# A change to a kernel

A Trainium2 kernel in Tile for eight cores. Each change is traced through the code before it is run; then its result is given, and at the end why.

## The inputs

From the reference program:

~~~python
kernel_name = 'mk_prb_d1_jaxref_r8_56cd9b'
~~~

The reference program's inputs, by name, type and shape, before any split over the cores:

~~~text
L0_attn_query: bfloat16 [16, 512, 128]
L0_attn_W_qkv: bfloat16 [384, 128]
L0_attn_b_qkv: bfloat16 [384]
L0_attn_W_out: bfloat16 [128, 128]
L0_attn_b_out: bfloat16 [128]
L0_attn_quantum_weights: bfloat16 [4, 8, 8]
L0_attn_photonic_phases: bfloat16 [16, 128]
L0_attn_entanglement_gates: bfloat16 [3, 8, 4]
L0_attn_superposition_logits: bfloat16 [4]
L0_ffn_Wg: bfloat16 [128, 8]
L0_ffn_W1: bfloat16 [8, 128, 512]
L0_ffn_b1: bfloat16 [8, 512]
L0_ffn_W2: bfloat16 [8, 512, 128]
L0_ffn_b2: bfloat16 [8, 128]
~~~

## The kernel

This version passes the check below. Lines that stand in the diff are not repeated here, as marked.

~~~python
import math
import concourse.bass as bass
import concourse.tile as tile
from concourse import mybir
from concourse.masks import make_identity
F32 = mybir.dt.float32
BF16 = mybir.dt.bfloat16
U16 = mybir.dt.uint16
I32 = mybir.dt.int32
AF = mybir.ActivationFunctionType
OP = mybir.AluOpType
AX = mybir.AxisListType
PI = math.pi
def input_shard_spec():
    return {"L0_attn_query": (("core_a", "core_b", "hbm"), None, None)}
def kernel(tc: tile.TileContext, ins: dict, outs: list) -> None:
    nc = tc.nc
    v, s, g, t, sy = nc.vector, nc.scalar, nc.gpsimd, nc.tensor, nc.sync
    ins = {k: h[:] for k, h in ins.items()}
    x = ins["L0_attn_query"].flatten_outer_dims()
    out = outs[0][:].flatten_outer_dims()
# ... lines 22 to 61 stand in the diff
        sl = C([128, 4], BF16, "sl")
        sy.dma_start(out=sl[:], in_=ins["L0_attn_superposition_logits"].partition_broadcast(128))
        wout = C([128, 128], BF16, "wout")
# ... lines 65 to 72 stand in the diff
        v.tensor_copy(idb[:], idf[:])
        ones = C([1, 128], BF16, "ones")
        g.memset(ones[:], 1.0)
        qbd = C([128, 2, 4, 8, 128], BF16, "qbd")
        g.memset(qbd[:].rearrange("p a b c d -> p (a b c d)").bitcast(F32), 0.0)
        mq = C([128, 8], F32, "mq")
        v.tensor_reduce(out=mq[:], in_=idf[:].rearrange("p (h q j) -> p q h j", h=2, q=8), axis=AX.XY, op=OP.add)
        md = C([128, 8], F32, "md")
        v.tensor_reduce(out=md[:], in_=idf[:].rearrange("p (q d) -> p q d", q=8), axis=AX.X, op=OP.add)
        def rsqrt(dst, a, n, its=2):
            yy = wk.tile([128, n], F32, name="yy", tag="yy%d" % n, bufs=1)
            v.tensor_scalar(dst.bitcast(I32), a.bitcast(I32), 1, None, OP.logical_shift_right)
            v.tensor_scalar(dst.bitcast(I32), dst.bitcast(I32), -1.0, 1597463007.0, OP.mult, OP.add)
            for _ in range(its):
                v.tensor_tensor(yy[:], dst, dst, OP.mult)
# ... lines 88 to 151 stand in the diff
        hp2 = C([128, 3, 7], F32, "hp2")
        v.tensor_scalar_mul(hp2[:], gt[:, :, 0:7, 1], 0.5)
        ht2 = C([128, 3, 7], F32, "ht2")
        v.tensor_scalar_mul(ht2[:], gt[:, :, 0:7, 0], 0.5)
        dl = C([128, 2, 6], F32, "dl")
        v.tensor_tensor(dl[:], hp2[:, 0:2, 1:7], hp2[:, 1:3, 0:6], OP.subtract)
        for c in range(2):
            ph_c = -c * PI / 2
            v.tensor_scalar(ang[:, c * 7:c * 7 + 7], hp2[:, 0, :], -1.0, ph_c, OP.mult, OP.add)
            a7 = ang[:, 14:18].rearrange("p (k c) -> p k c", c=2)
            v.tensor_scalar(a7[:, :, c], hp2[:, 1:3, 6], -1.0, ph_c, OP.mult, OP.add)
            v.memset(ang[:, 18 + c:19 + c], ph_c)
            ad = ang[:, 20:44].rearrange("p (k c h) -> p k c h", k=2, c=2)
            v.tensor_scalar_add(ad[:, :, c, :], dl[:], ph_c)
            al = ang[:, 44:86].rearrange("p (c k i) -> p c k i", c=2, k=3)
            v.tensor_scalar_add(al[:, c], ht2[:], -(1 - 2 * c) * PI / 4)
        v.tensor_scalar(ang[:, 0:20], ang[:, 0:20], phf[:], None, OP.add)
        v.tensor_scalar_mul(ang[:, 86:87], phf[:], 2.0)
        v.tensor_scalar_add(ang[:, 87:91], qwt[:, :, 0], -PI / 2)
        rr = C([128, 91], F32, "rr")
        v.tensor_scalar_add(ang[:], ang[:], PI / 2)
        MG = 12582912.0
        v.tensor_scalar(rr[:], ang[:], 1.0 / (2 * PI), MG, OP.mult, OP.add)
        v.tensor_scalar_add(rr[:], rr[:], -MG)
        v.scalar_tensor_tensor(ang[:], rr[:], -2 * PI, ang[:], OP.mult, OP.add)
        PIF = 3.1415925
# ... lines 178 to 183 stand in the diff
        v.tensor_tensor(le0[:], lam[:, :, 0, :], T[:, 0:14].rearrange("p (c i) -> p c i", c=2), OP.mult)
        Td = T[:, 20:44].rearrange("p (k c h) -> p k c h", k=2, c=2)
        nsd = C([128, 2, 6], F32, "nsd")
        v.tensor_scalar_mul(nsd[:], Td[:, :, 1, :], -1.0)
# ... lines 188 to 193 stand in the diff
                g.tensor_scalar(dg[:, k, 0, h, :], idb[:], Td[:, k, 0, h:h + 1], 1.0, OP.mult, OP.mult)
                g.tensor_scalar(dg[:, k, 1, h, :], idb[:], Td[:, k, 1, h:h + 1], 1.0, OP.mult, OP.mult)
                g.tensor_scalar(dg[:, k, 2, h, :], idb[:], nsd[:, k, h:h + 1], 1.0, OP.mult, OP.mult)
        dg7 = C([128, 4, 128], BF16, "dg7")
        for j in range(4):
            g.tensor_scalar(dg7[:, j, :], idb[:], T[:, 14 + j:15 + j], 1.0, OP.mult, OP.mult)
        gps = ap.tile([128, 8, 8], F32, name="gps", tag="a")
        for q in range(8):
            t.matmul(gps[:, q, :], xT32[:, q * 128:q * 128 + 128], wg[:], start=True, stop=True)
        gs = C([128, 8, 8], F32, "gs")
        v.tensor_copy(gs[:], gps[:])
        m1 = C([128, 8], F32, "m1")
        m2 = C([128, 8], F32, "m2")
        v.tensor_reduce(out=m1[:], in_=gs[:], axis=AX.X, op=OP.max)
        eq = C([128, 8, 8], F32, "eq")
        v.tensor_tensor(eq[:], gs[:], m1[:].unsqueeze(2).to_broadcast([128, 8, 8]), OP.is_equal)
        v.scalar_tensor_tensor(gs[:], eq[:], -1e30, gs[:], OP.mult, OP.add)
        v.tensor_reduce(out=m2[:], in_=gs[:], axis=AX.X, op=OP.max)
        eq2 = C([128, 8, 8], F32, "eq2")
        v.tensor_tensor(eq2[:], gs[:], m2[:].unsqueeze(2).to_broadcast([128, 8, 8]), OP.is_equal)
        v.tensor_tensor(m1[:], m1[:], m2[:], OP.subtract)
        s.activation(m1[:], m1[:], AF.Tanh, scale=0.5)
# ... lines 216 to 230 stand in the diff
            xp2 = ap.tile([128, 4, 2, 128], BF16, name="xp2", tag="a")
            for h4 in range(4):
                h = hh * 4 + h4
                for w in range(2):
                    t.transpose(xp2[:, h4, w, :], qk16[:, w * 8 + h].rearrange("p g d -> p (g d)"), idb[:])
            v.tensor_copy(X[:, hh * 4:hh * 4 + 4], xp2[:])
            n = 4 - hh
            s.activation(X2[:, hh * 4:hh * 4 + n, :], xp2[:, 0:n].rearrange("p a b c -> p a (b c)"), AF.Square)
        Y3 = C([128, 2, 3, 8, 128], BF16, "Y3")
        Xf = X[:].rearrange("p h w q -> p h (w q)")
        F = wk.tile([128, 2, 7, 256], BF16, name="F", bufs=1)
        Y = wk.tile([128, 2, 7, 256], BF16, name="Y")
        for h0, h1 in ((0, 4), (4, 7)):
            for c in range(2):
                for i in range(h0, h1):
                    (v, g)[c].tensor_scalar(F[:, c, i, :], X2[:, i, :], le0[:, c, i:i + 1], T[:, c * 7 + i:c * 7 + i + 1],
# ... lines 247 to 252 stand in the diff
            F = wk.tile([128, 2, 7, 256], BF16, name="F", bufs=1)
            for h0, h1 in ((0, 4), (4, 7)):
                s.activation(S2[:, :, h0:h1, :].rearrange("p c h n -> p c (h n)"),
                             Y[:, :, h0:h1, :].rearrange("p c h n -> p c (h n)"), AF.Square)
                v.tensor_tensor(ct[:, h0:h1], S2[:, 0, h0:h1], S2[:, 1, h0:h1], OP.add)
                for c in range(2):
                    for i in range(h0, h1):
                        (v, g)[c].tensor_scalar(F[:, c, i, :], ct[:, i, :], lam[:, c, k + 1, i:i + 1], 1.0, OP.mult, OP.add)
            Yn = wk.tile([128, 2, 7, 256], BF16, name="Y") if k == 0 else None
            def put(c, i0, n, z):
                if k == 0:
                    v.tensor_tensor(Yn[:, c, i0:i0 + n, :], F[:, c, i0:i0 + n, :], z, OP.mult)
                else:
                    for w in range(2):
                        v.tensor_tensor(Y3[:, w, c, i0:i0 + n, :], F[:, c, i0:i0 + n, w * 128:w * 128 + 128],
                                        z[:, :, w * 128:w * 128 + 128], OP.mult)
            for i0 in (0, 2, 4):
                for c in range(2):
                    z = ap.tile([128, 2, 256], F32, name="z", tag="a")
                    for ii in range(2):
                        h = i0 + ii
                        t.matmul(z[:, ii, :], dg[:, k, c, h, :], Y[:, 0, h + 1, :], start=True, stop=False)
                        t.matmul(z[:, ii, :], dg[:, k, 2 if c == 0 else 0, h, :], Y[:, 1, h + 1, :], start=False, stop=True)
                    put(c, i0, 2, z[:])
            z = ap.tile([128, 2, 256], F32, name="z", tag="a")
            for c in range(2):
                t.matmul(z[:, c, :], dg7[:, k * 2 + c, :], Xf[:, 7, :], start=True, stop=True)
            if k == 0:
                v.tensor_tensor(Yn[:, :, 6, :], F[:, :, 6, :], z[:], OP.mult)
            else:
                for w in range(2):
                    v.tensor_tensor(Y3[:, w, 0:2, 6, :], F[:, :, 6, w * 128:w * 128 + 128],
                                    z[:, :, w * 128:w * 128 + 128], OP.mult)
            Y = Yn
        for w in range(2):
            for c in range(2):
                v.tensor_scalar(Y3[:, w, c, 7, :], X[:, 7, w, :], T[:, 18 + c:19 + c], None, OP.mult)
# ... lines 290 to 322 stand in the diff
            t.transpose(vp[:, h, :], vs[:, h].rearrange("p g d -> p (g d)"), idb[:])
        vpr = vp[:].rearrange("p j (q x hf) -> p hf x q j", q=8, hf=2)
        for hf in range(2):
            s.copy(VL[:, :, hf], vpr[:, hf])
        VT = C([128, 8, 128], BF16, "VT", "Q4")
# ... lines 328 to 334 stand in the diff
                            OP.mult, OP.mult)
        wor = C([128, 8, 128], BF16, "wor")
        wor8 = C([128, 8, 8, 16], BF16, "wor8")
        v.tensor_copy(wor8[:], wout[:].rearrange("o (i d) -> o i d", d=16).unsqueeze(2).to_broadcast([128, 8, 8, 16]))
        for hh in range(2):
            wops = ap.tile([128, 4, 128], F32, name="wops", tag="a")
            for i4 in range(4):
# ... lines 342 to 347 stand in the diff
        v.tensor_scalar(sup[:], sl[:], slm[:], None, OP.subtract)
        e6 = C([128, 4], F32, "e6")
# ... lines 350 to 380 stand in the diff
            if sb == 0:
                s.activation(sup[:], sup[:], AF.Exp)
                v.tensor_reduce(out=sm[:], in_=sup[:], axis=AX.X, op=OP.add)
                v.reciprocal(sm[:], sm[:])
                v.tensor_scalar(sup[:], sup[:], sm[:], None, OP.mult)
# ... lines 386 to 398 stand in the diff
                for gh in range(2):
                    t.transpose(wp[:, c, gh, :], w16[:, c, gh, :], idb[:])
                v.tensor_scalar(wT[:, c], wp[:, c], sup[:, c:c + 1], None, OP.mult)
            Wb = wk.tile([128, 4, 4, 2, 64], BF16, name="Wb", tag=("F", "S2")[sb], bufs=1)
            for th in range(2):
                wvs = [ap.tile([128, 4, 2, 8, 8], F32, name="wv%d" % hf, tag="a") for hf in range(2)]
                for t2 in range(2):
                    for gg in range(8):
                        for hf in range(2):
                            lo = hf * 64
                            tt = th * 2 + t2
                            o = tt * 32 + (gg % 4) * 8
                            t.matmul(wvs[hf][:, :, t2, gg, :],
                                     Vb[lo:lo + 64, (sb * 4 + tt) * 8 + gg].rearrange("p a b -> p (a b)"),
# ... lines 413 to 421 stand in the diff
                v.tensor_scalar(amb[:, c], amb[:, c], e6[:, c:c + 1], sup[:, c:c + 1], OP.max, OP.min)
# ... lines 423 to 461 stand in the diff
                cc.wait_inc(cc.sems[n], 16, acquire=[ev[n][:]])
                sy.dma_start(out=outr[:, :, n * 4:n * 4 + 4, :], in_=ev[n][:].rearrange("r k (q c) -> r k q c", q=4))
~~~

## The check

Each version is built for the chip and then run in the instruction-level simulator with its race detector on. The run must end, and the outputs must be finite and agree with the reference within bounds. A version can fail by a data race, a semaphore race, a deadlock, NaN or inf, wrong values, a read of memory that it has not written, or a refusal by the build. The simulator fills memory that was never written with NaN and refuses most reads of bytes that still belong to an earlier tile. Tile gives a tile its slot at its first write; tiles of one tag take their slots in the order in which the code first writes them, while other ready work may be reordered; a deadlock over slots is found when the kernel is built.

## Change 1, to the kernel above

~~~diff
--- before.py
+++ after.py
@@ -22,40 +22,40 @@
     with (
         tc.tile_pool(name="con", bufs=1) as con,
         tc.tile_pool(name="wk", bufs=2) as wk,
-        tc.tile_pool(name="hp", bufs=3, space=bass.MemoryType.PSUM) as hp,
-        tc.tile_pool(name="fp", bufs=1, space=bass.MemoryType.PSUM) as fp,
+        tc.tile_pool(name="hp", bufs=2, space=bass.MemoryType.PSUM) as hp,
+        tc.tile_pool(name="fp", bufs=2, space=bass.MemoryType.PSUM) as fp,
         tc.tile_pool(name="ap", bufs=4, space=bass.MemoryType.PSUM) as ap,
     ):
         def C(shape, dt, name, tag=None):
             return con.tile(shape, dt, name=name, tag=tag or name)
-        xa = C([128, 8, 128], BF16, "xa")
-        xv = x.rearrange("(X g q) c -> q X g c", X=16, g=8)
-        for q in range(8):
-            (sy if q % 2 == 0 else s).dma_start(out=xa[q * 16:q * 16 + 16], in_=xv[q])
-        wqkv = C([128, 3, 128], BF16, "wqkv")
-        sy.dma_start(out=wqkv[:], in_=ins["L0_attn_W_qkv"].rearrange("(k p) c -> p k c", p=128))
+        xr = C([128, 8, 128], BF16, "xr")
+        xv = x.rearrange("(r q) c -> r q c", q=8)
+        for k in range(4):
+            (sy if k % 2 == 0 else s).dma_start(out=xr[k * 32:k * 32 + 32], in_=xv[k * 32:k * 32 + 32])
         gt = C([128, 3, 8, 4], BF16, "gt")
         sy.dma_start(out=gt[:].rearrange("p a b c -> p (a b c)"),
                      in_=ins["L0_attn_entanglement_gates"].rearrange("a b c -> (a b c)").partition_broadcast(128))
+        qwt = C([128, 4, 64], BF16, "qwt")
+        s.dma_start(out=qwt[:].rearrange("p a b -> p (a b)"),
+                    in_=ins["L0_attn_quantum_weights"].rearrange("a b c -> (a b c)").partition_broadcast(128))
         ph = C([128, 1], BF16, "ph")
         pp = ins["L0_attn_photonic_phases"]
         for gg in range(8):
-            g.dma_start(out=ph[gg * 16:(gg + 1) * 16, :], in_=bass.AP(pp.tensor, pp.offset, [[129, 16], [1, 1]]))
-        qwt = C([128, 4, 64], BF16, "qwt")
-        sy.dma_start(out=qwt[:].rearrange("p a b -> p (a b)"),
-                     in_=ins["L0_attn_quantum_weights"].rearrange("a b c -> (a b c)").partition_broadcast(128))
+            (sy, s)[gg % 2].dma_start(out=ph[gg * 16:(gg + 1) * 16, :], in_=bass.AP(pp.tensor, pp.offset, [[129, 16], [1, 1]]))
+        wqkv = C([128, 3, 128], BF16, "wqkv")
+        sy.dma_start(out=wqkv[:], in_=ins["L0_attn_W_qkv"].rearrange("(k p) c -> p k c", p=128))
         bq = C([1, 384], BF16, "bq")
         sy.dma_start(out=bq[:], in_=ins["L0_attn_b_qkv"].unsqueeze(0))
         wg16 = C([128, 8], BF16, "wg16")
         sy.dma_start(out=wg16[:], in_=ins["L0_ffn_Wg"])
         b1 = C([8, 512], BF16, "b1")
         sy.dma_start(out=b1[:], in_=ins["L0_ffn_b1"])
+        b2 = C([8, 128], BF16, "b2")
+        sy.dma_start(out=b2[:], in_=ins["L0_ffn_b2"])
         w1 = C([128, 8, 512], BF16, "w1")
         w1d = ins["L0_ffn_W1"].rearrange("e c h -> c e h")
         w2 = C([128, 8, 4, 128], BF16, "w2")
         w2d = ins["L0_ffn_W2"].rearrange("e (p b) c -> p e b c", b=4)
-        b2 = C([1, 8, 128], BF16, "b2")
-        sy.dma_start(out=b2[:], in_=ins["L0_ffn_b2"].unsqueeze(0))
         for e in range(0, 8, 2):
             sy.dma_start(out=w1[:, e:e + 2, :], in_=w1d[:, e:e + 2, :])
             sy.dma_start(out=w2[:, e:e + 2], in_=w2d[:, e:e + 2])
@@ -65,8 +65,10 @@
         sy.dma_start(out=wout[:], in_=ins["L0_attn_W_out"])
         bo = C([1, 128], BF16, "bo")
         sy.dma_start(out=bo[:], in_=ins["L0_attn_b_out"].unsqueeze(0))
-        xr = C([128, 8, 128], BF16, "xr")
-        sy.dma_start(out=xr[:], in_=x.rearrange("(r q) c -> r q c", q=8))
+        z0 = C([128, 1], F32, "z0")
+        v.memset(z0[:], 0.0)
+        z1 = C([128, 1], F32, "z1")
+        s.activation(z1[:], z0[:], AF.Sin)
         idf = C([128, 128], F32, "idf")
         make_identity(nc, idf[:])
         idb = C([128, 128], BF16, "idb")
@@ -88,64 +90,6 @@
                 v.tensor_tensor(yy[:], yy[:], a, OP.mult)
                 v.tensor_scalar(yy[:], yy[:], -0.5, 1.5, OP.mult, OP.add)
                 v.tensor_tensor(dst, dst, yy[:], OP.mult)
-        st = C([128, 8, 6], F32, "st")
-        mv = C([128, 8, 2], F32, "mv")
-        for b in range(8):
-            v.bn_stats(st[:, b, :], xa[:, b, :])
-        for b in range(8):
-            v.bn_aggr(mv[:, b, :], st[:, b, :])
-        rstd = C([128, 8], F32, "rstd")
-        ve = C([128, 8], F32, "ve")
-        v.tensor_scalar_add(ve[:], mv[:, :, 1], 1e-5)
-        rsqrt(rstd[:], ve[:], 8, 3)
-        nmr = C([128, 8], F32, "nmr")
-        v.scalar_tensor_tensor(nmr[:], mv[:, :, 0], -1.0, rstd[:], OP.mult, OP.mult)
-        xn = C([128, 8, 128], F32, "xn")
-        for b in range(8):
-            if b % 2 == 0:
-                v.tensor_scalar(xn[:, b, :], xa[:, b, :], mv[:, b, 0:1], rstd[:, b:b + 1], OP.subtract, OP.mult)
-            else:
-                s.activation(xn[:, b, :], xa[:, b, :], AF.Identity, bias=nmr[:, b:b + 1], scale=rstd[:, b:b + 1])
-        wqkT = C([128, 256], BF16, "wqkT")
-        wvT = C([128, 128], F32, "wvT")
-        wps = ap.tile([128, 3, 128], BF16, name="wps", tag="a")
-        for k in range(3):
-            t.transpose(wps[:, k, :], wqkv[:, k, :], idb[:])
-        s.copy(wqkT[:], wps[:, 0:2, :].rearrange("p a b -> p (a b)"))
-        s.copy(wvT[:], wps[:, 2, :])
-        wg = C([128, 8], F32, "wg")
-        v.tensor_copy(wg[:], wg16[:])
-        xT32 = C([128, 1024], F32, "xT32")
-        xT16 = C([128, 1024], BF16, "xT16")
-        xg32 = xT32[:].rearrange("c (p g) -> c g p", g=8)
-        xg16 = xT16[:].rearrange("c (p g) -> c g p", g=8)
-        for hh in range(2):
-            xp = ap.tile([128, 4, 128], F32, name="xp", tag="a")
-            for b in range(4):
-                t.transpose(xp[:, b, :], xn[:, hh * 4 + b, :], idf[:])
-            s.copy(xg16[:, hh * 4:hh * 4 + 4, :], xp[:])
-            v.tensor_copy(xg32[:, hh * 4:hh * 4 + 4, :], xp[:])
-        qk16 = C([128, 16, 8, 16], BF16, "qk16", "Q4")
-        sq = C([128, 8, 256], F32, "sq", "S8")
-        ss = C([128, 8, 16], F32, "ss")
-        nr = C([128, 8, 16], F32, "nr")
-        pjs = []
-        for pr in range(4):
-            pj = ap.tile([128, 2, 256], F32, name="pj", tag="a")
-            pjs.append(pj)
-            t.matmul(pj[:], ones[:], bq[:, 0:256].unsqueeze(1).to_broadcast([1, 2, 256]), start=True, stop=False)
-            for b2i in range(2):
-                t.matmul(pj[:, b2i, :], xg16[:, pr * 2 + b2i], wqkT[:], start=False, stop=(b2i == 1))
-            s.activation(sq[:, pr * 2:pr * 2 + 2, :], pj[:], AF.Square)
-            v.tensor_reduce(out=ss[:, pr * 2:pr * 2 + 2, :],
-                            in_=sq[:, pr * 2:pr * 2 + 2, :].rearrange("p b (h d) -> p b h d", d=16), axis=AX.X, op=OP.add)
-        ssf = ss[:].rearrange("p a b -> p (a b)")
-        v.tensor_scalar_max(ssf, ssf, 1e-24)
-        rsqrt(nr[:].rearrange("p a b -> p (a b)"), ssf, 128)
-        for pr in range(4):
-            v.tensor_tensor(qk16[:, :, pr * 2:pr * 2 + 2, :].rearrange("p h b d -> p b h d"),
-                            pjs[pr][:].rearrange("p b (h d) -> p b h d", d=16),
-                            nr[:, pr * 2:pr * 2 + 2, :].unsqueeze(3).to_broadcast([128, 2, 16, 16]), OP.mult)
         ang = C([128, 91], F32, "ang")
         phf = C([128, 1], F32, "phf")
         v.tensor_copy(phf[:], ph[:])
@@ -178,6 +122,7 @@
         v.tensor_scalar(ang[:], ang[:], PIF, -PIF, OP.min, OP.max)
         T = C([128, 91], F32, "T")
         s.activation(T[:], ang[:], AF.Sin)
+        s.activation(z1[:], T[:, 0:1], AF.Gelu)
         lam = C([128, 2, 3, 7], F32, "lam")
         v.tensor_scalar(lam[:].rearrange("p a b c -> p (a b c)"), T[:, 44:86], math.sqrt(2.0), -1.0, OP.mult, OP.add)
         le0 = C([128, 2, 7], F32, "le0")
@@ -188,6 +133,64 @@
         kap = C([128, 4], F32, "kap")
         v.tensor_tensor(kap[:], T[:, 87:91], T[:, 87:91], OP.mult)
         v.tensor_scalar(kap[:], kap[:], -0.0225, 0.0625, OP.mult, OP.add)
+        st = C([128, 8, 6], F32, "st")
+        mv = C([128, 8, 2], F32, "mv")
+        for b in range(8):
+            v.bn_stats(st[:, b, :], xr[:, b, :])
+        for b in range(8):
+            v.bn_aggr(mv[:, b, :], st[:, b, :])
+        rstd = C([128, 8], F32, "rstd")
+        ve = C([128, 8], F32, "ve")
+        v.tensor_scalar_add(ve[:], mv[:, :, 1], 1e-5)
+        rsqrt(rstd[:], ve[:], 8, 3)
+        nmr = C([128, 8], F32, "nmr")
+        v.scalar_tensor_tensor(nmr[:], mv[:, :, 0], -1.0, rstd[:], OP.mult, OP.mult)
+        xn = C([128, 8, 128], F32, "xn")
+        for b in range(8):
+            if b % 2 == 0:
+                v.tensor_scalar(xn[:, b, :], xr[:, b, :], mv[:, b, 0:1], rstd[:, b:b + 1], OP.subtract, OP.mult)
+            else:
+                s.activation(xn[:, b, :], xr[:, b, :], AF.Identity, bias=nmr[:, b:b + 1], scale=rstd[:, b:b + 1])
+        wqkT = C([128, 256], BF16, "wqkT")
+        wvT = C([128, 128], F32, "wvT")
+        wps = ap.tile([128, 3, 128], BF16, name="wps", tag="a")
+        for k in range(3):
+            t.transpose(wps[:, k, :], wqkv[:, k, :], idb[:])
+        s.copy(wqkT[:], wps[:, 0:2, :].rearrange("p a b -> p (a b)"))
+        s.copy(wvT[:], wps[:, 2, :])
+        wg = C([128, 8], F32, "wg")
+        v.tensor_copy(wg[:], wg16[:])
+        xT32 = C([128, 1024], F32, "xT32")
+        xT16 = C([128, 1024], BF16, "xT16")
+        xg32 = xT32[:].rearrange("c (p g) -> c g p", g=8)
+        xg16 = xT16[:].rearrange("c (p g) -> c g p", g=8)
+        for hh in range(2):
+            xp = ap.tile([128, 4, 128], F32, name="xp", tag="a")
+            for b in range(4):
+                t.transpose(xp[:, b, :], xn[:, hh * 4 + b, :], idf[:])
+            s.copy(xT16[:, hh * 512:hh * 512 + 512], xp[:].rearrange("p a b -> p (a b)"))
+            v.tensor_copy(xT32[:, hh * 512:hh * 512 + 512], xp[:].rearrange("p a b -> p (a b)"))
+        qk16 = C([128, 16, 8, 16], BF16, "qk16", "Q4")
+        sq = C([128, 8, 256], F32, "sq", "S16")
+        ss = C([128, 8, 16], F32, "ss")
+        nr = C([128, 8, 16], F32, "nr")
+        pjs = []
+        for pr in range(4):
+            pj = ap.tile([128, 2, 256], F32, name="pj", tag="a")
+            pjs.append(pj)
+            t.matmul(pj[:], ones[:], bq[:, 0:256].unsqueeze(1).to_broadcast([1, 2, 256]), start=True, stop=False)
+            for b2i in range(2):
+                t.matmul(pj[:, b2i, :], xg16[:, pr * 2 + b2i], wqkT[:], start=False, stop=(b2i == 1))
+            s.activation(sq[:, pr * 2:pr * 2 + 2, :], pj[:], AF.Square)
+            v.tensor_reduce(out=ss[:, pr * 2:pr * 2 + 2, :],
+                            in_=sq[:, pr * 2:pr * 2 + 2, :].rearrange("p b (h d) -> p b h d", d=16), axis=AX.X, op=OP.add)
+        ssf = ss[:].rearrange("p a b -> p (a b)")
+        v.tensor_scalar_max(ssf, ssf, 1e-24)
+        rsqrt(nr[:].rearrange("p a b -> p (a b)"), ssf, 128)
+        for pr in range(4):
+            v.tensor_tensor(qk16[:, :, pr * 2:pr * 2 + 2, :].rearrange("p h b d -> p b h d"),
+                            pjs[pr][:].rearrange("p b (h d) -> p b h d", d=16),
+                            nr[:, pr * 2:pr * 2 + 2, :].unsqueeze(3).to_broadcast([128, 2, 16, 16]), OP.mult)
         dg = C([128, 2, 3, 6, 128], BF16, "dg", "D9")
         for k in range(2):
             for h in range(6):
@@ -216,15 +219,28 @@
         v.tensor_scalar(m1[:], m1[:], 0.5, 0.5, OP.mult, OP.add)
         v.tensor_scalar(m2[:], m1[:], -1.0, 1.0, OP.mult, OP.add)
         cw = C([128, 8, 8], F32, "cw")
-        v.tensor_tensor(cw[:], eq[:], m1[:].unsqueeze(2).to_broadcast([128, 8, 8]), OP.mult)
+        cwq = cw[:].rearrange("p e q -> p q e")
+        v.tensor_tensor(eq[:], eq[:], m1[:].unsqueeze(2).to_broadcast([128, 8, 8]), OP.mult)
         v.tensor_tensor(eq2[:], eq2[:], m2[:].unsqueeze(2).to_broadcast([128, 8, 8]), OP.mult)
-        v.tensor_tensor(cw[:], cw[:], eq2[:], OP.add)
+        v.tensor_tensor(cwq, eq[:], eq2[:], OP.add)
+        cwp = ap.tile([64, 128], F32, name="cwp", tag="a")
+        t.transpose(cwp[:], cw[:].rearrange("p e q -> p (e q)"), idf[:])
+        cwT = C([64, 128], BF16, "cwT")
+        s.copy(cwT[:], cwp[:])
+        cwd = tc.dram_tile([64, 128], BF16, name="cwd")
+        sy.dma_start(out=cwd[:, :], in_=cwT[:])
+        cwB = C([128, 8, 1024], BF16, "cwB", "S16")
+        sy.dma_start(out=cwB[:].rearrange("p e m -> p (e m)"), in_=cwd[:, :].rearrange("a b -> (a b)").partition_broadcast(128))
         b1p = ap.tile([128, 4, 8], BF16, name="b1p", tag="a")
         b1r = b1[:].rearrange("e (p b) -> e b p", b=4)
         for hb in range(4):
             t.transpose(b1p[:, hb, :], b1r[:, hb, :], idb[0:8, 0:8])
         b1t = C([128, 4, 8], F32, "b1t")
         v.tensor_copy(b1t[:], b1p[:])
+        b2p = ap.tile([128, 8], BF16, name="b2p", tag="a")
+        t.transpose(b2p[:], b2[:], idb[0:8, 0:8])
+        b2t = C([128, 8], F32, "b2t")
+        v.tensor_copy(b2t[:], b2p[:])
         X = C([128, 8, 2, 128], BF16, "X", "xn")
         X2 = C([128, 7, 256], BF16, "X2")
         for hh in range(2):
@@ -247,6 +263,22 @@
                                             OP.mult, OP.add)
             for c in range(2):
                 v.tensor_tensor(Y[:, c, h0:h1], F[:, c, h0:h1], Xf[:, h0 + 1:h1 + 1, :], OP.mult)
+        vn = C([128, 8, 128], F32, "vn")
+        sqv = C([128, 8, 128], F32, "sqv")
+        ssv = C([128, 8, 8], F32, "ssv")
+        nrv = C([128, 8, 8], F32, "nrv")
+        for hh in range(2):
+            pv = ap.tile([128, 4, 128], F32, name="pv", tag="a")
+            t.matmul(pv[:], ones[:], bq[:, 256:384].unsqueeze(1).to_broadcast([1, 4, 128]), start=True, stop=False)
+            for b in range(4):
+                t.matmul(pv[:, b, :], xg32[:, hh * 4 + b], wvT[:], start=False, stop=(b == 3))
+            s.copy(vn[:, hh * 4:hh * 4 + 4, :], pv[:])
+            s.activation(sqv[:, hh * 4:hh * 4 + 4, :], pv[:], AF.Square)
+            v.tensor_reduce(out=ssv[:, hh * 4:hh * 4 + 4, :],
+                            in_=sqv[:, hh * 4:hh * 4 + 4, :].rearrange("p b (h d) -> p b h d", d=16), axis=AX.X, op=OP.add)
+        ssvf = ssv[:].rearrange("p a b -> p (a b)")
+        v.tensor_scalar_max(ssvf, ssvf, 1e-24)
+        rsqrt(nrv[:].rearrange("p a b -> p (a b)"), ssvf, 64)
         for k in range(2):
             S2 = wk.tile([128, 2, 7, 256], BF16, name="S2", bufs=1)
             ct = wk.tile([128, 7, 256], BF16, name="ct", bufs=1)
@@ -290,33 +322,37 @@
         v.tensor_scalar_mul(Y3[:, 1, 2], Y3[:, 1, 0], -1.0)
         for gg in range(8):
             sy.dma_start(out=qbd[gg * 16:gg * 16 + 16, :, gg % 4], in_=Y3[gg * 16:gg * 16 + 16, 0, 0:2])
-        vn = C([128, 8, 128], F32, "vn", "S8")
-        ssv = C([128, 8, 8], F32, "ssv")
-        nrv = C([128, 8, 8], F32, "nrv")
-        pvs = []
-        for hh in range(2):
-            pv = hp.tile([128, 4, 128], F32, name="pv", tag="h")
-            pvs.append(pv)
-            t.matmul(pv[:], ones[:], bq[:, 256:384].unsqueeze(1).to_broadcast([1, 4, 128]), start=True, stop=False)
-            for b in range(4):
-                t.matmul(pv[:, b, :], xg32[:, hh * 4 + b], wvT[:], start=False, stop=(b == 3))
-            s.activation(vn[:, hh * 4:hh * 4 + 4, :], pv[:], AF.Square)
-            v.tensor_reduce(out=ssv[:, hh * 4:hh * 4 + 4, :],
-                            in_=vn[:, hh * 4:hh * 4 + 4, :].rearrange("p b (h d) -> p b h d", d=16), axis=AX.X, op=OP.add)
-        ssvf = ssv[:].rearrange("p a b -> p (a b)")
-        v.tensor_scalar_max(ssvf, ssvf, 1e-24)
-        rsqrt(nrv[:].rearrange("p a b -> p (a b)"), ssvf, 64)
-        for hh in range(2):
-            v.tensor_tensor(vn[:, hh * 4:hh * 4 + 4, :].rearrange("p b (h d) -> p b h d", d=16),
-                            pvs[hh][:].rearrange("p b (h d) -> p b h d", d=16),
+        K3 = Y3[:, 1]
+        sqss, E_s, w16s = [], [], []
+        for sb in range(2):
+            sqs = wk.tile([128, 2, 16, 2, 8], F32, name="sqs", bufs=2)
+            sqss.append(sqs)
+            sps = [ap.tile([128, 16, 16], F32, name="sp%d" % gh, tag="a") for gh in range(2)]
+            for col in range(16):
+                hf, q = col // 8, col % 8
+                for cc in range(2):
+                    for tt in range(4):
+                        p = q * 16 + sb * 8 + tt * 2 + hf
+                        for gh in range(2):
+                            lo = gh * 64
+                            t.matmul(sps[gh][tt * 32:tt * 32 + 32, col, :],
+                                     qbd[lo:lo + 64, cc, :, :, p].rearrange("p a b -> p (a b)"),
+                                     K3[lo:lo + 64, cc:cc + 2, :, p], start=(cc == 0), stop=(cc == 1))
+            for gh in range(2):
+                s.activation(sqs[:, gh].rearrange("p a b c -> p (a b c)"), sps[gh][:].rearrange("p a b -> p (a b)"), AF.Square)
+        for hh in range(2):
+            g.tensor_tensor(vn[:, hh * 4:hh * 4 + 4, :].rearrange("p b (h d) -> p b h d", d=16),
+                            vn[:, hh * 4:hh * 4 + 4, :].rearrange("p b (h d) -> p b h d", d=16),
                             nrv[:, hh * 4:hh * 4 + 4, :].unsqueeze(3).to_broadcast([128, 4, 8, 16]), OP.mult)
         sg = C([128, 8, 16], F32, "sg")
         v.tensor_reduce(out=sg[:], in_=vn[:].rearrange("p b (h d) -> p b d h", d=16), axis=AX.X, op=OP.add)
         v.tensor_scalar(sg[:], sg[:], 0.0, 2.0, OP.is_ge, OP.mult)
         v.tensor_scalar_add(sg[:], sg[:], -1.0)
-        vs = C([128, 8, 8, 16], BF16, "vs", "xa")
-        v.tensor_tensor(vs[:].rearrange("p h g d -> p g h d"), vn[:].rearrange("p g (h d) -> p g h d", d=16),
-                        sg[:].unsqueeze(2).to_broadcast([128, 8, 8, 16]), OP.mult)
+        vs = C([128, 8, 8, 16], BF16, "vs")
+        for hh in range(2):
+            b4 = slice(hh * 4, hh * 4 + 4)
+            g.tensor_tensor(vs[:, :, b4].rearrange("p h g d -> p g h d"), vn[:, b4].rearrange("p g (h d) -> p g h d", d=16),
+                            sg[:, b4].unsqueeze(2).to_broadcast([128, 4, 8, 16]), OP.mult)
         VL = C([128, 8, 2, 8, 8], BF16, "VL")
         vp = ap.tile([128, 8, 128], BF16, name="vp", tag="a")
         for h in range(8):
@@ -328,7 +364,7 @@
         vp2 = ap.tile([128, 8, 128], BF16, name="vp2", tag="a")
         for k in range(8):
             t.transpose(vp2[:, k, :], VL[:, k].rearrange("p a b c -> p (a b c)"), idb[:])
-        v.tensor_copy(VT[:], vp2[:])
+        s.copy(VT[:], vp2[:])
         Vb = C([128, 64, 8, 16], BF16, "Vb")
         for q in range(8):
             g.tensor_scalar(Vb[:, :, q, :], VT[:].rearrange("p a (b d) -> p (a b) d", d=16), mq[:, q:q + 1], 1.0,
@@ -342,6 +378,9 @@
                 i = hh * 4 + i4
                 t.matmul(wops[:, i4, :], wor8[:, i].rearrange("o q d -> o (q d)"), idb[:], start=True, stop=True)
             v.tensor_scalar(wor[:, hh * 4:hh * 4 + 4], wops[:], T[:, 86:87], None, OP.mult)
+        wob = C([128, 8, 8, 128], BF16, "wob", "qbd")
+        for q in range(8):
+            g.tensor_scalar(wob[:, :, q, :], wor[:], md[:, q:q + 1], 1.0, OP.mult, OP.mult)
         slm = C([128, 1], F32, "slm")
         v.tensor_reduce(out=slm[:], in_=sl[:], axis=AX.X, op=OP.max)
         sup = C([128, 4], F32, "sup")
@@ -350,31 +389,13 @@
         sm = C([128, 1], F32, "sm")
         e12 = C([128, 1], F32, "e12")
         v.memset(e12[:], 1e-12)
-        K3 = Y3[:, 1]
-        am = C([128, 2, 4, 512], BF16, "am")
+        am = C([128, 4, 2, 512], BF16, "am")
         for sb in range(2):
-            sqs = wk.tile([128, 2, 16, 2, 8], F32, name="sqs", bufs=1)
-            sps = [ap.tile([128, 16, 16], F32, name="sp%d" % gh, tag="a") for gh in range(2)]
-            for col in range(16):
-                hf, q = col // 8, col % 8
-                for cc in range(2):
-                    for tt in range(4):
-                        p = q * 16 + sb * 8 + tt * 2 + hf
-                        for gh in range(2):
-                            lo = gh * 64
-                            t.matmul(sps[gh][tt * 32:tt * 32 + 32, col, :],
-                                     qbd[lo:lo + 64, cc, :, :, p].rearrange("p a b -> p (a b)"),
-                                     K3[lo:lo + 64, cc:cc + 2, :, p], start=(cc == 0), stop=(cc == 1))
-            if sb == 1:
-                wob = C([128, 8, 8, 128], BF16, "wob", "qbd")
-                for q in range(8):
-                    g.tensor_scalar(wob[:, :, q, :], wor[:], md[:, q:q + 1], 1.0, OP.mult, OP.mult)
-            for gh in range(2):
-                s.activation(sqs[:, gh].rearrange("p a b c -> p (a b c)"), sps[gh][:].rearrange("p a b -> p (a b)"), AF.Square)
-            A = wk.tile([128, 32, 8], F32, name="A", bufs=1)
+            sqs = sqss[sb]
+            A = wk.tile([128, 32, 8], F32, name="A", bufs=2)
             sqv = sqs[:].rearrange("p g a b c -> p (g a) b c")
             v.tensor_tensor(A[:], sqv[:, :, 0, :], sqv[:, :, 1, :], OP.add)
-            mx = wk.tile([128, 32], F32, name="mx", bufs=1)
+            mx = wk.tile([128, 32], F32, name="mx", bufs=2)
             v.tensor_reduce(out=mx[:], in_=A[:], axis=AX.X, op=OP.max)
             v.tensor_tensor(A[:], A[:], mx[:].unsqueeze(2).to_broadcast([128, 32, 8]), OP.subtract)
             E_ = wk.tile([128, 4, 32, 8], F32, name="E_", tag="Y")
@@ -386,13 +407,19 @@
                 v.tensor_scalar_mul(e6[:], sup[:], 1e-6)
             for c in range(4):
                 s.activation(E_[:, c], A[:], AF.Exp, scale=kap[:, c:c + 1])
-            Z = wk.tile([128, 128], F32, name="Z", bufs=1)
+            E_s.append(E_)
+        for sb in range(2):
+            E_ = E_s[sb]
+            Z = wk.tile([128, 128], F32, name="Z", bufs=2)
             Ev = E_[:].rearrange("p c n j -> p (c n) j")
             v.tensor_reduce(out=Z[:], in_=Ev, axis=AX.X, op=OP.add)
             v.reciprocal(Z[:], Z[:])
             v.tensor_tensor(Ev, Ev, Z[:].unsqueeze(2).to_broadcast([128, 128, 8]), OP.mult)
-            w16 = wk.tile([128, 4, 2, 128], BF16, name="w16", tag="ct", bufs=1)
-            s.activation(w16[:].rearrange("p a b c -> p (a b c)"), Ev.rearrange("p a b -> p (a b)"), AF.Sqrt, bias=e12[:])
+            w16 = wk.tile([128, 4, 2, 128], BF16, name="w16", bufs=2)
+            sqi = s.activation(w16[:].rearrange("p a b c -> p (a b c)"), Ev.rearrange("p a b -> p (a b)"), AF.Sqrt, bias=e12[:])
+            w16s.append(w16)
+        for sb in range(2):
+            w16 = w16s[sb]
             wT = wk.tile([128, 4, 2, 128], BF16, name="wT")
             wp = ap.tile([128, 4, 2, 128], BF16, name="wp", tag="a")
             for c in range(4):
@@ -413,9 +440,9 @@
                                      wT[lo:lo + 64, :, gg // 4, o:o + 8], start=True, stop=True)
                 for hf in range(2):
                     s.copy(Wb[:, :, th * 2:th * 2 + 2, hf, :], wvs[hf][:].rearrange("p c t g i -> p c t (g i)"))
-            Wi = Wb[:].rearrange("p c t f u -> p (c t f u)").bitcast(U16)
-            amb = am[:, sb]
-            ami = amb.rearrange("p c n -> p (c n)").bitcast(U16)
+            Wi = Wb[:].rearrange("p c t f u -> p c (t f u)").bitcast(U16)
+            amb = am[:, :, sb]
+            ami = amb.bitcast(U16)
             v.tensor_scalar(ami, Wi, 0x7FFF, None, OP.bitwise_and)
             v.tensor_scalar(Wi, Wi, 0x8000, None, OP.bitwise_and)
             for c in range(4):
@@ -423,39 +450,40 @@
             v.tensor_tensor(ami, ami, Wi, OP.bitwise_or)
             v.tensor_tensor(amb[:, 0:2], amb[:, 0:2], amb[:, 2:4], OP.add)
             v.tensor_tensor(amb[:, 0], amb[:, 0], amb[:, 1], OP.add)
-        tmp = C([128, 8, 8, 128], BF16, "tmp")
-        for e in range(8):
-            hT = wk.tile([128, 4, 1024], BF16, name="hT")
+        tmp = C([128, 8, 1024], BF16, "tmp")
+        def expert(e):
             w1r = w1[:, e, :].rearrange("c (p b) -> c b p", b=4)
             for n in range(2):
+                hT = wk.tile([128, 4, 512], BF16, name="hT", bufs=3)
                 for hb in range(4):
                     hps = hp.tile([128, 512], F32, name="hps", tag="h")
                     t.matmul(hps[:], w1r[:, hb, :], xT16[:, n * 512:n * 512 + 512], start=True, stop=True)
-                    s.activation(hT[:, hb, n * 512:n * 512 + 512], hps[:], AF.Gelu, bias=b1t[:, hb, e:e + 1])
-                fo = fp.tile([128, 4, 128], F32, name="fo", tag="f")
-                t.matmul(fo[:], ones[:], b2[:, e, :].unsqueeze(1).to_broadcast([1, 4, 128]), start=True, stop=False)
-                for q4 in range(4):
-                    q = n * 4 + q4
-                    for hb in range(4):
-                        t.matmul(fo[:, q4, :], hT[:, hb, q * 128:q * 128 + 128], w2[:, e, hb, :], start=False,
-                                 stop=(q4 == 3 and hb == 3))
-                v.tensor_tensor(tmp[:, e, n * 4:n * 4 + 4, :], fo[:],
-                                cw[:, n * 4:n * 4 + 4, e].unsqueeze(2).to_broadcast([128, 4, 128]), OP.mult)
+                    s.activation(hT[:, hb, :], hps[:], AF.Gelu, bias=b1t[:, hb, e:e + 1])
+                fo = fp.tile([128, 512], F32, name="fo", tag="f")
+                for hb in range(4):
+                    t.matmul(fo[:], w2[:, e, hb, :], hT[:, hb, :], start=(hb == 0), stop=(hb == 3))
+                v.scalar_tensor_tensor(tmp[:, e, n * 512:n * 512 + 512], fo[:], b2t[:, e:e + 1],
+                                       cwB[:, e, n * 512:n * 512 + 512], OP.add, OP.mult)
+        for e in range(5):
+            expert(e)
+        with tc.issue_after(sqi.ins):
+            for e in range(5, 8):
+                expert(e)
         outr = out.rearrange("(k r q) c -> r k q c", k=8, q=8)
         yo = [C([128, 512], BF16, "yo%d" % n) for n in range(2)]
-        ev = [C([128, 8, 512], BF16, "ev%d" % n, ("D9", "S8")[n]) for n in range(2)]
+        ev = [C([128, 8, 512], BF16, "ev%d" % n, ("D9", "Y3")[n]) for n in range(2)]
         with tc.collective(replica_groups=[list(range(8))], shared_outs=[e_[:] for e_ in ev], sems=2) as cc:
             for n in range(2):
                 yp = hp.tile([128, 4, 128], F32, name="yp", tag="h")
                 t.matmul(yp[:], ones[:], bo[:].unsqueeze(1).to_broadcast([1, 4, 128]), start=True, stop=False)
                 t.matmul(yp[:], idb[:], xr[:, n * 4:n * 4 + 4, :], start=False, stop=False)
                 for e in range(8):
-                    t.matmul(yp[:], idb[:], tmp[:, e, n * 4:n * 4 + 4, :], start=False, stop=False)
-                for sb in range(2):
-                    ms = am[:, sb, 0].rearrange("p (r i) -> p r i", i=8)
-                    for i in range(8):
-                        t.matmul(yp[sb * 64:sb * 64 + 64], ms[:, :, i], wob[:, i, n * 4:n * 4 + 4, :], start=False,
-                                 stop=(i == 7))
+                    for q4 in range(4):
+                        m = (n * 4 + q4) * 128
+                        t.matmul(yp[:, q4, :], tmp[:, e, m:m + 128], idb[:], start=False, stop=False)
+                ms = am[:, 0].rearrange("p s (r i) -> p (s r) i", i=8)
+                for i in range(8):
+                    t.matmul(yp[:], ms[:, :, i], wob[:, i, n * 4:n * 4 + 4, :], start=False, stop=(i == 7))
                 v.tensor_copy(yo[n][:], yp[:].rearrange("p q c -> p (q c)"))
                 cc.remote_dma_broadcast_einops(ev[n][:], yo[n][:], remote_sem=cc.sems[n], repeat="R p f -> S p R f")
             for n in range(2):
~~~

### Trace

1. Hunks, in order:
   - Pools: `hp` 3→2, `fp` 1→2, `ap` stays 4.
   - `xa` is removed. `xr` is loaded early in four blocks, the `ph` loads move from `g` to `sy`/`s`, and `b2` becomes [8,128].
   - `z0`/`z1` warm-ups are added. The layer-norm and q/k block moves after the angle block and reads `xr`. `sq` takes tag `S16`.
   - `cw` becomes [p,e,q], followed by a transpose, a DRAM tile `cwd` and `cwB` (tag `S16`); `b2t` is new.
   - The v block moves to `ap`, with own-tag `vn` and `sqv`.
   - The score matmuls move up, `sqs` gets two slots, `vs` loses tag `xa`, and `wob` is written earlier.
   - The softmax splits into loops, with `A`, `mx`, `Z`, `w16` at two slots. `am` is reordered.
   - Experts are computed transposed, with `hT` at three half-size slots and `issue_after`.
   - `ev[1]` takes tag `Y3`, and the final sums change.

2. PSUM banks. `hp` 2 + `fp` 2 + `ap` 4 = 8. `fo` and `hps` [128,512] F32 are 2048 bytes, one bank each; `yp` and `pv` [128,4,128] F32 are also one bank each. The Trainium skill's PSUM page gives 8 banks of 2 KiB, so this fits exactly.

3. Does the new `xr` layout still feed `xg16` correctly? `xr[r,q,c]` is row r*8+q. Block b=q transposes to columns q*128+r. With r = X*8+g that is column (q*16+X)*8+g, which is `(p g)` with p = q*16+X. For q=0, r=9: column 9, p=1, g=1; the old code put X=1, g=1 there. For q=7, r=127: column 1023, p=127, g=7. The contiguous writes into `xT16[:, hh*512:...]` match. `gps` still reads column block q. Closed.

4. Gate weights. `eq` is [p,q,e], and `cwq` views `cw` as p q e, so the sum lands at e*8+q. `t.transpose(cwp[:], ...)` gives [64,128], fp32 to fp32, 512 bytes per partition. `cwd` flattened is e*1024+q*128+r, and `cwB[:, e, m]` has m = q*128+r, the same column as `xT16`. The write of `cwd` and its broadcast read are a data dependency through a tile, for which Tile makes the wait. `cwB` reuses `sq`'s slot; `sq`'s last reader is the `ss` reduction, which precedes it. Closed.

5. Expert. `fo` = `w2[:, e, hb, :]`ᵀ @ `hT[:, hb, :]` is [c, m], with hidden unit p*4+hb on both sides. Start at hb=0, stop at hb=3. `b2t[:, e:e+1]` is per output channel c, filled by transposing [8,128] with `idb[0:8,0:8]`. `scalar_tensor_tensor` has one PSUM input, `fo`, and SBUF `cwB`: legal. Then `tmp[:, e, m:m+128]` as lhsT with `idb` gives [r,c] in `yp[:, q4, :]`. For n=1, q4=3, m=896, the end is 1024: in bounds.

6. Attention sum. `am[:, 0]` is [p,2,512]; splitting 512 as (r 64, i 8) makes s stride 512 = 64*8, so `(s r)` merges to 128 columns of stride 8. Output rows 0–63 are sb 0 and 64–127 sb 1, as the removed `yp[sb*64:...]` had. `amb` is [p,4,512] and `Wi` [p,4,512]: equal shapes.

7. Scores and v. Per column, cc=0 then cc=1 in each quadrant `tt*32`; gh 0 and 1 write different banks `sp0`, `sp1`, so no two row tiles share a bank. `vn` is copied from `pv` to SBUF before `g.tensor_tensor`, so GpSimd reads no PSUM. `wob` takes `qbd`'s slot after the last `sps` matmul, which is now earlier in the code. `ev[1]` takes `Y3`'s after `K3`'s last read.

8. Can the slots deadlock? Tag `a` holds four `pj`, all released by the `qk16` multiplies before `gps` is needed. `pv` tiles are drained by ACT. `Y` has two slots: `Y`, `Yn`, `E_` 0, `E_` 1; both old tiles end in the k loop. The `issue_after(sqi.ins)` edge holds experts 5–7's Gelu behind the second Sqrt, which needs no `h` or `f` tile. No cycle.

9. Does SBUF hold it? `vn`, `sqv`, `S16`, `vs` and the doubled slots all grow, and nearly every tile is printed, so the total can be formed. Bytes per partition, `con`:
   - inputs `xr` 2048, `gt` 192, `qwt` 512, `ph` 2, `wqkv` 768, `bq` 768, `wg16` 16: 4306
   - `b1` 1024, `b2` 256, `w1` 8192, `w2` 8192: 21970
   - `sl`, `wout`, `bo`, `z0`, `z1`, `idf`, `idb`, `ones` 1552: 23522
   - `qbd` 16384, `mq`, `md` 64, angle tiles about 1600, statistics 352: 41922
   - `xn` 4096, `wqkT`, `wvT`, `wg` 1056, `xT32`, `xT16` 6144, `Q4` 4096: 57314
   - `S16` 16384, `ss`, `nr` 1024, `D9` 9216, `dg7` 1024: 84962
   - gate tiles 832, `cw`, `cwT` 512, `b1t`, `b2t` 160, `X2` 3584, `Y3` 12288: 102338
   - `vn`, `sqv` 8192, `ssv`, `nrv` 512, `sg` 512, `vs` 2048, `VL` 2048: 115650
   - `Vb` 16384, `wor`, `wor8` 4096, `am` 8192, `tmp` 16384, `yo` 2048: 162754

10. `wk`: `yy` 800, `F` 7168, `Y` 2×7168 = 14336, `S2` 7168, `ct` 3584, `sqs` 4096, `A` 2048, `mx` 256, `Z` 1024, `w16` 4096, `wT` 4096, `hT` 3×4096 = 12288. Sum 60960. Total 223714 bytes, about 218.5 KiB, before padding.

11. Against which limit? The Trainium skill's SBUF page gives 224 KiB active per partition on trn2, about 208 KiB (212992) after the 16 KiB descriptor scratch. The total is over by 10722 bytes. Cross-check on the version before: `S8` 8192 instead of 16384, `vn` inside it, no `sqv`, `vs` inside `xa`, `b2` 2048, `hT` 16384, single `sqs`/`A`/`mx`/`Z`, `w16` inside `ct`. That is about 147.9 KB + 57.2 KB = 205.1 KB (200.3 KiB), which fits under 208 KiB. The count is therefore consistent with the passing code, and the growth of about 18.2 KiB crosses the limit.

12. Could sharing rescue it? All three on-chip pools stay open in one `with`, and each tag keeps its own slots, so no `wk` tile borrows `con` space. Only an allocator that left out the scratch would fit it (229376 bytes). The `ph` DMAs leave the `g` queue, yet no printed line gives the scratch back.

13. Weighing. Layouts, accumulation, slot order and engine rules close. The space total does not: 218.5 KiB against about 208 KiB, met when the pools are laid out at build and independent of schedule. The forecast is a refusal by the build for lack of SBUF; the remaining doubt is whether the 16 KiB scratch is really reserved here.

Verdict before the run: the build refuses it (chance of passing: 22 in 100).

### Result

The version was refused by the build.

~~~text
ValueError: Not enough space for pool "wk" with 59.53125 kb per partition, max_allocated=0 in MemoryType.SB. There was 48.4375 kb per partition left
Pool allocated at kernel.py:36
~~~

## Trying a fix

Steps 9 to 11 found this fault. Step 10's 60960 bytes are the message's 59.53125 kb for `wk`; only 48.4375 kb remains beside `con`, 11360 bytes short. Slots of dead tiles must therefore hold later ones, leaving the change's buffer counts alone.

~~~diff
--- before.py
+++ after.py
@@ -265,5 +265,5 @@
                 v.tensor_tensor(Y[:, c, h0:h1], F[:, c, h0:h1], Xf[:, h0 + 1:h1 + 1, :], OP.mult)
         vn = C([128, 8, 128], F32, "vn")
-        sqv = C([128, 8, 128], F32, "sqv")
+        sqv = C([128, 8, 128], F32, "sqv", "X2")
         ssv = C([128, 8, 8], F32, "ssv")
         nrv = C([128, 8, 8], F32, "nrv")
@@ -349,5 +349,5 @@
         v.tensor_scalar(sg[:], sg[:], 0.0, 2.0, OP.is_ge, OP.mult)
         v.tensor_scalar_add(sg[:], sg[:], -1.0)
-        vs = C([128, 8, 8, 16], BF16, "vs")
+        vs = C([128, 8, 8, 16], BF16, "vs", "xT32")
         for hh in range(2):
             b4 = slice(hh * 4, hh * 4 + 4)
@@ -390,5 +390,5 @@
         e12 = C([128, 1], F32, "e12")
         v.memset(e12[:], 1e-12)
-        am = C([128, 4, 2, 512], BF16, "am")
+        am = C([128, 4, 2, 512], BF16, "am", "D9")
         for sb in range(2):
             sqs = sqss[sb]
@@ -472,5 +472,5 @@
         outr = out.rearrange("(k r q) c -> r k q c", k=8, q=8)
         yo = [C([128, 512], BF16, "yo%d" % n) for n in range(2)]
-        ev = [C([128, 8, 512], BF16, "ev%d" % n, ("D9", "Y3")[n]) for n in range(2)]
+        ev = [C([128, 8, 512], BF16, "ev%d" % n, ("Vb", "Y3")[n]) for n in range(2)]
         with tc.collective(replica_groups=[list(range(8))], shared_outs=[e_[:] for e_ in ev], sems=2) as cc:
             for n in range(2):
~~~

`am` in `D9` saves 8192 bytes, `sqv` in `X2` 3584 net, `vs` in `xT32` 2048: 13824 against 11360 needed, so 2464 remain. `ev[0]` moves to `Vb`, last read before the collective, because `am` is read inside it. Each earlier tile's last read precedes its successor's first write in the code, so no slot cycle is expected. A fault hidden behind the space refusal remains possible, such as in the DRAM tile or `issue_after`. Chance of passing: 77 in 100.

The patched version passed the check.

The run confirms that the patched version builds and passes; it was not run on a chip. It cures the fault: no buffer is removed. It gives up some freedom of order: `sqv` waits for the last reads of `X2`, and `ev[0]` is free only after the last reads of `Vb`. By the count, `am` and `sqv` alone save 11776 bytes, so `vs` is margin, and no run tested it alone. `vs` could also lie in `xn`.

## Why change 1 failed

The deciding rule is that each tag in `con` and `wk` keeps its own slots, sized to its largest tile, and all must fit together in the roughly 208 KiB per partition that the Trainium skill's SBUF page calls usable. Before the change, `S8` took 8192 bytes where `S16` takes 16384 for `cwB`, `vn` lay inside `S8` and `w16` inside `ct`, there was no `sqv`, and `sqs`, `A`, `mx` and `Z` had one slot each.

On a chip. The build refuses this version, so no program exists and nothing reaches a chip.

The trace in hindsight. The forecast was right, by the right cause; steps 9 to 11 decided it.

Step 9's total "162754" omits `slm`, `sup`, `e6`, `sm` and `e12`, 44 bytes: 162798 before padding. Step 11's "over by 10722" is therefore low; the shortage was 11360. The remaining gap is likely mostly padding of small tiles.

Step 12's "All three on-chip pools" is wrong: the `with` opens five, `con`, `wk`, `hp`, `fp` and `ap`. Step 9 also counts `vs` among what grows, but its own 2048 bytes only replace the 2048 of `xa`, which change 1 removes; the sums are not affected.

The doubt about the scratch is settled in substance: about 212,800 less the 49600 bytes left leaves about 163,200 for `con`, about 450 above the trace's sum, so a full 224 KiB was not available. The patched version also ran to the end and passed, so layouts, accumulation and slot order hold there as steps 3 to 8 found.

To carry over. Where a change adds tiles, gives tiles own tags, enlarges a shared tag or raises `bufs` in a nearly full kernel, add up every slot of all SBUF pools that are open together in bytes, tiny tiles and padding included, against about 208 KiB per partition.
